# A change to a kernel

A Trainium2 kernel in raw Bass. Each change is traced through the code before it is run; then its result is given, and at the end why.

## The inputs

The reference program's inputs, by name, type and shape:

~~~text
L0_attn_x: float32 [4, 1024, 128]
L0_attn_W_qkv_v: float32 [32, 128]
L0_attn_W_qkv_u: float32 [384, 32]
L0_attn_W_o_v: float32 [32, 128]
L0_attn_W_o_u: float32 [128, 32]
L0_ffn_gate_w1: float32 [128, 128]
L0_ffn_gate_b1: float32 [128]
L0_ffn_gate_w2: float32 [8, 128]
L0_ffn_gate_b2: float32 [8]
L0_ffn_W1: float32 [512, 128]
L0_ffn_b1: float32 [512]
L0_ffn_W2: float32 [128, 512]
L0_ffn_b2: float32 [128]
L0_ffn_TW1: float32 [8, 512, 128]
L0_ffn_Tb1: float32 [8, 512]
L0_ffn_TW2: float32 [8, 128, 512]
L0_ffn_Tb2: float32 [8, 128]
L1_attn_Wq: float32 [128, 128]
L1_attn_Wk: float32 [128, 128]
L1_attn_Wv: float32 [128, 128]
L1_ffn_Wqkv: float32 [6, 128, 3072]
L1_ffn_q_scale: float32 [6, 64]
L1_ffn_k_scale: float32 [6, 64]
L1_ffn_Wo: float32 [6, 1024, 128]
L1_ffn_ln_g: float32 [6, 128]
L1_ffn_ln_b: float32 [6, 128]
L1_ffn_W1: float32 [6, 128, 682]
L1_ffn_b1: float32 [6, 682]
L1_ffn_W2: float32 [6, 341, 128]
L1_ffn_b2: float32 [6, 128]
~~~

## The kernel

This version passes the check below. Parts that the changes do not touch are left out, as marked.

~~~python
from contextlib import ExitStack
import concourse.bass as bass
import numpy as np
from concourse import mybir
F32 = mybir.dt.float32
BF16 = mybir.dt.bfloat16
ALU = mybir.AluOpType
ACT = mybir.ActivationFunctionType
AX_X = mybir.AxisListType.X
P = 128
BATCH, SEQ, DIM = 4, 1024, 128
TOKENS = BATCH * SEQ
TILES = TOKENS // P
TPB = SEQ // P
CH = 512
CHUNKS = TOKENS // CH
HEADS = 16
HD = DIM // HEADS
RANK = 32
FF, EXPERTS = 512, 8
DEPTH, DH, WIN = 6, 64, 32
INNER = HEADS * DH
# ... lines 23 to 25 left out
PARTS = 6
Q_PART = (0, 0, 1, 1, 0, 2)
K_PART = (0, 1, 0, 1, 2, 0)
KROWS = PARTS * HD
GH = 4
GROUPS = BATCH * HEADS // GH
SM_SCALE = 1.0 / float(np.sqrt(np.float32(HD)))
FIRST = 1
def ds(start, n):
    return bass.ds(start, n)
def semaphores(nc, ctx, tag):
# ... lines 37 to 40 left out
    def sem(name, start=FIRST):
        taken.append(nc.alloc_semaphore(f"{tag}_{name}"))
        if start:
            nc.sync.sem_inc(taken[-1], start)
        return taken[-1]
    ctx.callback(clear)
    return sem
# ... lines 48 to 65 left out
def build(nc, A, out_dram):
    with ExitStack() as whole:
        def keep(name, shape, dt=F32):
            return whole.enter_context(nc.sbuf_tensor(name, shape, dt))
# ... lines 70 to 74 left out
        q_parts = nc.dram_tensor("q_parts", [BATCH * P, PARTS, SEQ], BF16, kind="Internal").ap()
        k_parts = nc.dram_tensor("k_parts", [BATCH * P, PARTS, SEQ], BF16, kind="Internal").ap()
        with ExitStack() as ctx:
            loaded = semaphores(nc, ctx, "s0")("loaded", 0)
            with nc.Block() as block:
                @block.sync
                def _(sp):
# ... lines 82 to 85 left out
                def _(dve):
                    nc.vector.memset(ones[:, :], 1.0 / DIM)
                    nc.vector.memset(eps[:, :], EPS)
        with ExitStack() as ctx:
            vals = ctx.enter_context(nc.sbuf_tensor("a1_vals", [P, TILES, HEADS, HD + 1], F32))
# ... lines 91 to 95 left out
        with ExitStack() as ctx:
            vals = ctx.enter_context(nc.sbuf_tensor("a2_vals", [P, TILES, HEADS, HD + 1], F32))
# ... lines 98 to 101 left out
        XS = keep("XS", [P, BATCH * (SEQ + 1)])
        windowed(nc, A, XT, ident, ones, eps, XS)
        last_norm(nc, XT, XS, ones, eps, out_dram)
def project(nc, A, tag, XT, X0, vals, q_parts, k_parts, low_rank):
    with ExitStack() as ctx:
        def sb(name, shape, dt=F32):
            return ctx.enter_context(nc.sbuf_tensor(f"{tag}p_{name}", shape, dt))
        sem = semaphores(nc, ctx, f"{tag}p")
        KD = RANK if low_rank else DIM
        wdown = sb("wdown", [DIM, RANK])
        w = sb("w", [KD, 3 * DIM])
        src = sb("src", [KD, CH])
        part = sb("part", [P, 2, 3, CH], BF16)
# ... lines 115 to 117 left out
        p_v = ctx.enter_context(nc.psum_tensor(f"{tag}p_pv", [P, 4, DIM], F32))
        weights, down, src_ready = sem("weights", 0), sem("down"), sem("src_ready")
        projected, first, rest1 = sem("projected"), sem("first"), sem("rest1")
        second, third, v_ready, v_kept = sem("second"), sem("third"), sem("v_ready"), sem("v_kept")
        stored = [sem("q_stored", 0), sem("k_stored", 0)]
        with nc.Block() as block:
            @block.sync
            def _(sp):
# ... lines 126 to 132 left out
                for c in range(CHUNKS):
                    b, col = c // 2, c % 2 * CH
                    for s, (order, dst) in enumerate(((Q_PART, q_parts), (K_PART, k_parts))):
                        sp.wait_ge(third, 2 * c + s + 1 + FIRST)
                        for g, j in enumerate(order):
                            sp.dma_start(dst[b * P:(b + 1) * P, g, col:col + CH],
                                         part[:, s, j, :]).then_inc(stored[s], 16)
# ... lines 140 to 142 left out
            def _(pe):
                pe.wait_ge(weights, 32 if low_rank else 48)
                with pe.Fori(0, CHUNKS) as c:
# ... lines 146 to 151 left out
                    for s in range(2):
                        nc.tensor.matmul(p_qk[:, s, :], w[:, s * DIM:(s + 1) * DIM], src[:, :],
                                         start=True, stop=True).then_inc(projected, 1)
                    pe.wait_ge(v_kept, c + FIRST)
                    for t in range(4):
                        mm = nc.tensor.matmul(p_v[:, t, :], src[:, t * P:(t + 1) * P],
                                              w[:, 2 * DIM:3 * DIM], start=True, stop=True)
                    mm.then_inc(v_ready, 1)
            @block.scalar
            def _(act):
                with act.Fori(0, CHUNKS) as c:
                    if low_rank:
                        act.wait_ge(down, c + 1 + FIRST)
                        act.wait_ge(v_ready, c + FIRST)
                        nc.scalar.copy(src[:, :], p_src[0:RANK, :]).then_inc(src_ready, 1)
                    else:
                        act.wait_ge(v_ready, c + FIRST)
                        nc.scalar.copy(src[:, :], XT[:, ds(c * CH + X0, CH)]).then_inc(src_ready, 1)
                    act.wait_ge(v_ready, c + 1 + FIRST)
                    nc.scalar.copy(vals[:, ds(c * 4, 4), :, 0:HD],
                                   p_v[:, :, :].rearrange("p t (h d) -> p t h d", h=HEADS)).then_inc(v_kept, 1)
            @block.vector
            def _(dve):
                ones_col = vals[:, :, :, HD:HD + 1].rearrange("p t h o -> p (t h) o")
                nc.vector.memset(ones_col, 1.0)
                for c in range(CHUNKS):
                    for s in range(2):
                        n = 2 * c + s
                        dve.wait_ge(projected, n + 1 + FIRST)
                        if c:
                            dve.wait_ge(stored[s], c * PARTS * 16)
                        nc.vector.tensor_copy(part[:, s, 0, :], p_qk[:, s, :]).then_inc(first, 1)
                        dve.wait_ge(first, n + 1 + FIRST)
                        nc.vector.tensor_tensor(rest[:, s, 0, :], p_qk[:, s, :], part[:, s, 0, :],
                                                ALU.subtract).then_inc(rest1, 1)
                        dve.wait_ge(rest1, n + 1 + FIRST)
                        nc.vector.tensor_copy(part[:, s, 1, :], rest[:, s, 0, :]).then_inc(second, 1)
                        dve.wait_ge(second, n + 1 + FIRST)
# ... lines 190 to 204 stand in the diff
        mrow = sb("mrow", [GH * TPB, 3, P], BF16)
        mrest = sb("mrest", [GH * TPB, P])
        osum = sb("osum", [P, CH])
        rsum = sb("rsum", [P, 4 * GH, 1])
        cmask = sb("cmask", [P, 3, P])
        cmaskb = sb("cmaskb", [P, 3, P], BF16)
        p_s = ctx.enter_context(nc.psum_tensor(f"{tag}_ps", [P, PAIRED, 2, CH], F32))
        p_r = ctx.enter_context(nc.psum_tensor(f"{tag}_pr", [P, 3, CH], F32))
        p_o = ctx.enter_context(nc.psum_tensor(f"{tag}_po", [P, CH], F32))
        if causal:
            steps = [(hq, kt, max(0, kt * P - hq * CH)) for hq in range(2) for kt in range(4 * hq + 4)]
            chunks = [(h, qt, kc, min(CH, (qt + 1) * P - kc * CH)) for qt in range(TPB)
                      for h in range(GH) for kc in range(qt * P // CH + 1)]
        else:
            steps = [(hq, kt, 0) for hq in range(2) for kt in range(TPB)]
# ... lines 220 to 237 stand in the diff
                ring.append(("out", 1))
            if s == NS - 3:
                ring.append(("rows", 0))
        ring += [("none", 0)] * (-len(ring) % 3)
        at = {use: i for i, use in enumerate(ring)}
        def turned(use):
            return p_r[:, at[use] % 3, :].rearrange("p (a h d) -> p a h d", a=4, h=GH)
        def rows_bank():
            return p_r[0:GH * TPB, at["rows", 0] % 3, 0:P]
        operands, consts, m_stored = sem("operands", 0), sem("consts", 0), sem("m_stored", 0)
        maxima, max_read = sem("maxima"), sem("max_read")
        m_all, m_turned, m_lead, m_left, m_mid, m_split = (
            sem("m_all"), sem("m_turned"), sem("m_lead"), sem("m_left"), sem("m_mid"), sem("m_split"))
        scores, exped, weighted = sem("scores"), sem("exped"), sem("weighted", FIRST + 1)
        o_kept, o_turned, o_inv, o_stored = sem("o_kept"), sem("o_turned"), sem("o_inv"), sem("o_stored")
        v_ready, cast, zeroed, ones_set = sem("v_ready"), sem("cast"), sem("zeroed"), sem("ones_set")
        with nc.Block() as block:
# ... lines 255 to 299 stand in the diff
                    h, qt, kc, width = chunks[k]
                    dve.wait_ge(maxima, g * NC + (k + 1) + FIRST)
                    nc.vector.reduce_max(mpart[:, h, qt, kc:kc + 1], p_r[:, at["chunk", k] % 3, 0:width],
                                         AX_X).then_inc(max_read, 1)
                def finish_maxima(g):
                    dve.wait_ge(max_read, (g + 1) * NC + FIRST)
                    nc.vector.tensor_reduce(mcol[:, :], mpart[:, :, :, :].rearrange("p h q c -> p (h q) c"),
                                            AX_X, ALU.max).then_inc(m_all, 1)
                    dve.wait_ge(m_turned, g + 1 + FIRST)
                    rows = rows_bank()
                    nc.vector.tensor_copy(mrow[:, 0, :], rows).then_inc(m_lead, 1)
                    dve.wait_ge(m_lead, g + 1 + FIRST)
                    nc.vector.tensor_tensor(mrest[:, :], rows, mrow[:, 0, :], ALU.subtract).then_inc(m_left, 1)
                    dve.wait_ge(m_left, g + 1 + FIRST)
                    nc.vector.tensor_copy(mrow[:, 1, :], mrest[:, :]).then_inc(m_mid, 1)
                    dve.wait_ge(m_mid, g + 1 + FIRST)
                    nc.vector.tensor_tensor(mrow[:, 2, :], mrest[:, :], mrow[:, 1, :],
                                            ALU.subtract).then_inc(m_split, 1)
                def normalise(u, half, pos):
                    dve.wait_ge(o_turned, u + 2 + FIRST)
                    nc.vector.reciprocal(rsum[:, :, :],
                                         turned(("out", 1 - half))[:, :, :, HD:HD + 1].rearrange("p a h o -> p (a h) o")).then_inc(o_inv, 1)
                    dve.wait_ge(o_inv, u + 2 + FIRST)
                    tile, head = pos
                    dst = attn[:, ds(tile + 4 * half, 4), ds(head * HD, GH * HD)]
                    nc.vector.tensor_tensor(
                        dst.rearrange("p a (h d) -> p a h d", h=GH),
                        turned(("out", 1 - half))[:, :, :, 0:HD],
                        rsum[:, :, :].rearrange("p (a h) o -> p a h o", a=4).broadcast_to([P, 4, GH, HD]),
# ... lines 329 to 349 stand in the diff
                pe.wait_ge(cast, 1 + FIRST)
                pe.wait_ge(ones_set, 1 + FIRST)
                def bank_free(use, g):
                    i = at[use] - 3
                    while ring[i][0] == "none" or g is None and ring[i][0] == "out":
                        i -= 3
                    what, k = ring[i]
                    before = i < 0
                    if g is None:
                        if not before and what == "chunk":
                            pe.wait_ge(max_read, k + 1 + FIRST)
                    elif what == "chunk":
                        pe.wait_ge(max_read, (g if before else g + 1) * NC + k + 1 + FIRST)
                    elif what == "out":
# ... lines 364 to 375 stand in the diff
                    mm.then_inc(maxima, 1)
                def turn_maxima(g):
# ... lines 378 to 412 stand in the diff
                    bank_free(use, g)
                    dst = turned(use)
                    for t in range(4):
# ... lines 416 to 473 stand in the diff
                dst = turned(use)
                for t in range(4):
                    mm = nc.tensor.transpose(dst[:, t, :, :].rearrange("p h d -> p (h d)"),
                                             osum[:, t * P:(t + 1) * P], ident[:, :])
                mm.then_inc(o_turned, 1)
            @block.scalar
            def _(act):
                def rows_of(par, g):
                    act.wait_ge(m_split, g + 1 + FIRST)
                    for j in range(3):
                        r = KROWS + j
                        act.dma_start(QS[r:r + 1, par, :, :].rearrange("p h t -> p (h t)")
                                      .rearrange("p (r c) -> p r c", c=P),
                                      mrow[:, j, :]).then_inc(m_stored, 16)
                def keep_out(u, before):
# ... lines 489 to 514 stand in the diff
    with ExitStack() as ctx:
        def sb(name, shape, dt=F32):
            return ctx.enter_context(nc.sbuf_tensor(f"{tag}f_{name}", shape, dt))
        sem = semaphores(nc, ctx, f"{tag}f")
        stage = sb("stage", [P, CH])
        turned = sb("turned", [P, CH])
        low = sb("low", [RANK, CH])
        wdown = sb("wdown", [DIM, RANK])
        wup = sb("wup", [RANK, DIM])
        resid, sq, sd = sb("resid", [P, CH]), sb("sq", [P, CH]), sb("sd", [P, CH])
        p_t = ctx.enter_context(nc.psum_tensor(f"{tag}f_pt", [P, CH], F32))
        p_low = ctx.enter_context(nc.psum_tensor(f"{tag}f_plow", [P, CH], F32))
        p_y = ctx.enter_context(nc.psum_tensor(f"{tag}f_py", [P, CH], F32))
        stat = ctx.enter_context(nc.psum_tensor(f"{tag}f_stat", [P, 2, CH], F32))
        ln = {k: sem(f"ln_{k}") for k in ("resid", "mean", "sq", "var", "sd", "inv", "cent", "out")}
        weights, staged, t_done, t_kept, low_done, low_kept, y_done = (
            sem("weights", 0), sem("staged"), sem("t_done"), sem("t_kept"), sem("low_done"), sem("low_kept"),
            sem("y_done"))
        with nc.Block() as block:
            if low_rank:
                @block.sync
                def _(sp):
# ... lines 537 to 539 left out
            def _(pe):
                if low_rank:
                    pe.wait_ge(weights, 32)
                with pe.Fori(0, CHUNKS) as c:
                    pe.wait_ge(staged, c + 1 + FIRST)
                    pe.wait_ge(ln["resid"], c + FIRST)
                    for t in range(4):
                        mm = nc.tensor.transpose(p_t[:, t * P:(t + 1) * P], stage[:, t * P:(t + 1) * P],
                                                 ident[:, :])
                    mm.then_inc(t_done, 1)
# ... lines 550 to 558 left out
            def _(act):
                with act.Fori(0, CHUNKS) as c:
                    if low_rank:
                        act.wait_ge(t_done, c + 1 + FIRST)
                        nc.scalar.copy(turned[:, :], p_t[:, :]).then_inc(t_kept, 1)
                        act.wait_ge(low_done, c + 1 + FIRST)
                        nc.scalar.copy(low[:, :], p_low[0:RANK, :]).then_inc(low_kept, 1)
                    layer_norm_act(nc, act, stat, sd, eps, ln, c)
            @block.vector
            def _(dve):
                with dve.Fori(0, CHUNKS) as c:
# ... lines 570 to 578 left out
def expert_ffn(nc, A, XT, X0, ones, eps):
    WC = 2 * FF + FF // P + 1
    B1, B2 = 2 * FF, 2 * FF + FF // P
    with ExitStack() as ctx:
        def sb(name, shape, dt=F32):
            return ctx.enter_context(nc.sbuf_tensor(f"ffn_{name}", shape, dt))
        sem = semaphores(nc, ctx, "ffn")
# ... lines 586 to 592 left out
        xb = sb("xb", [P, SEQ])
# ... lines 594 to 603 left out
        p_y = ctx.enter_context(nc.psum_tensor("ffn_py", [P, CH], F32))
        stat = ctx.enter_context(nc.psum_tensor("ffn_stat", [P, 2, CH], F32))
        ln = {k: sem(f"ln_{k}") for k in ("resid", "mean", "sq", "var", "sd", "inv", "cent", "out")}
        weights, x_in, h_done, h_sum, h_tot, h_mean, g_done, gated, merged_s = (
            sem("weights", 0), sem("x_in"), sem("h_done"), sem("h_sum"), sem("h_tot"), sem("h_mean"),
            sem("g_done"), sem("gated"), sem("merged"))
        u_done, u_kept, y_done = sem("u_done"), sem("u_kept"), sem("y_done")
        with nc.Block() as block:
            @block.sync
            def _(sp):
# ... lines 614 to 618 left out
            def _(pe):
                pe.wait_ge(weights, 96)
                with pe.Fori(0, BATCH) as b:
# ... lines 622 to 633 left out
                    for half in range(2):
# ... lines 635 to 645 left out
                        for f in range(4):
                            mm = nc.tensor.matmul(p_y[:, :], merged[:, FF + f * P:FF + (f + 1) * P],
                                                  u[:, f, :], start=f == 0, stop=f == 3)
                        mm.then_inc(y_done, 1)
                        layer_norm_pe(nc, pe, stat, ones, resid, sq, ln, b * 2 + half)
            @block.scalar
            def _(act):
                act.wait_ge(weights, 96)
                with act.Fori(0, BATCH) as b:
# ... lines 655 to 668 left out
            def _(dve):
                dve.wait_ge(weights, 96)
                with dve.Fori(0, BATCH) as b:
                    dve.wait_ge(u_done, b * 8 + FIRST)
                    nc.vector.tensor_copy(xb[:, :], XT[:, ds(b * SEQ + X0, SEQ)]).then_inc(x_in, 1)
# ... lines 674 to 676 left out
                    nc.vector.tensor_scalar(hmean[:, :], ones[:, :], htot[:, 0:1], float(DIM) / SEQ, ALU.mult,
# ... lines 678 to 688 left out
                    for half in range(2):
# ... lines 690 to 694 left out
                        layer_norm_dve(nc, dve, stat, resid, sq, sd, XT[:, ds(b * SEQ + (X0 + half * CH), CH)],
                                       ln, b * 2 + half)
def windowed(nc, A, XT, ident, ones, eps, XS):
    PAIR = 2 * P
    PPL = TOKENS // PAIR
    PPB = SEQ // PAIR
    PAIRS = DEPTH * PPL
    BCOLS = SEQ + 1
    KCH = [(0, P), (P, 2 * P), (2 * P, DI)]
    QH = 4
    with ExitStack() as ctx:
        def sb(name, shape, dt=F32):
            return ctx.enter_context(nc.sbuf_tensor(f"w_{name}", shape, dt))
        sem = semaphores(nc, ctx, "w")
# ... lines 709 to 716 left out
        rot = sb("rot", [P, 4, SEQ])
# ... lines 718 to 747 left out
        probs = sb("probs", [P, 4, 2, QH, 2 * WIN])
        probsT = sb("probsT", [P, 4, 2, QH, 2, WIN])
        V = sb("V", [P, 2, INNER])
# ... lines 751 to 760 left out
        p_r = [ctx.enter_context(nc.psum_tensor(f"w_pr{j}", [P, 2, PAIR], F32)) for j in range(3)]
        p_c = ctx.enter_context(nc.psum_tensor("w_pc", [P, 2, PAIR], F32))
        UNIT_BANK = (p_r[2], p_r[0], p_r[1], p_r[2], p_r[0], p_r[1], p_r[2], p_r[0])
        N2_BANK = p_r[1]
        T_BANK = p_r[2]
        F_BANK = (p_r[0], p_r[1], p_r[2])
        RK_BANK = (p_r[0], p_r[1], p_r[2], p_r[0])
        V_BANK = (p_r[1], p_r[2], p_r[0], p_r[1])
# ... lines 769 to 777 left out
        LOADS = ("consts", "wk", "wq", "wv", "wo", "w1", "w2", "vecs", "vcarry", "vshift")
        S = {k: sem(k, 0) for k in LOADS}
        S.update({k: sem(k) for k in (
# ... lines 781 to 784 left out
            *(f"{k}{j}" for k in ("rk", "kt") for j in range(4)),
# ... lines 786 to 788 left out
        S["x2"] = sem("x2", FIRST + PPL)
        def col(m):
            return m % PPL * PAIR + m % PPL // PPB
        with nc.Block() as block:
            @block.sync
            def _(sp):
                sp.dma_start(rot[:, :, :], A["c_rot"]).then_inc(S["consts"], 16)
                sp.dma_start(ksum[:, :, :], A["c_wmask"]).then_inc(S["consts"], 16)
                sp.dma_start(qT[:, 0:4, :], A["c_headcast"]).then_inc(S["consts"], 16)
                sp.dma_start(headsum[:, :, :], A["c_headsum"]).then_inc(S["consts"], 16)
                for dst, name in ((notfirst, "c_notfirst"), (center, "c_center"), (scales, "w_scales")):
                    sp.dma_start(dst[:, :], A[name]).then_inc(S["consts"], 16)
# ... lines 801 to 813 left out
                def carry_v(m):
                    sp.wait_ge(S["valued"], m + FIRST)
                    sp.dma_start(Vp[0:WIN, 0, :], V[P - WIN:P, 1, :]).then_inc(S["vcarry"], 16)
                def shift_v(m):
                    sp.wait_ge(S["vk1"], m + 1 + FIRST)
                    sp.dma_start(Vp[WIN:P, 0, :], V[0:P - WIN, 0, :]).then_inc(S["vshift"], 16)
                    sp.dma_start(Vp[0:WIN, 1, :], V[P - WIN:P, 0, :]).then_inc(S["vshift"], 16)
                    sp.wait_ge(S["vk3"], m + 1 + FIRST)
                    sp.dma_start(Vp[WIN:P, 1, :], V[0:P - WIN, 1, :]).then_inc(S["vshift"], 16)
                load_k(0), load_q(0), load_v(0), load_o(0), load_1(0), load_2(0)
                sp.wait_ge(S["cleared"], 1 + FIRST)
                for l in range(DEPTH):
# ... lines 826 to 838 left out
                    with sp.Fori(0, PPL - 3) as i:
# ... lines 840 to 852 left out
            def _(pool):
                for tile in (V, Vp):
# ... lines 855 to 858 left out
                pool.wait_ge(S["consts"], 7 * 16)
                def table(tab, a, m, done):
                    lo = m % PPB * PAIR
                    at = m // PPL * 4 + 2 * a
                    nc.gpsimd.tensor_tensor(
                        tab[:, :, :], rot[:, 2 * a:2 * a + 2, ds(lo, PAIR)],
                        scales[:, ds(at, 2)].unsqueeze(2).broadcast_to([P, 2, PAIR]), ALU.mult).then_inc(S[done], 1)
# ... lines 866 to 896 left out
                def scale_probs(g, m):
                    pool.wait_ge(S[f"rden{g}"], m + 1 + FIRST)
                    p = probs[:, g, :, :, :].rearrange("p t c j -> p (t c) j")
# ... lines 900 to 925 left out
                with nc.Fori(0, PAIRS - 4, engines=bass.OrderedEngineSet([pool.engine]), hint_back_edge=True) as i:
# ... lines 927 to 931 left out
            def _(pe):
                def unit(u, m):
# ... lines 934 to 944 left out
                    for j in range(2):
                        f = (u % 4 * 2 + j) * P
                        mm = nc.tensor.matmul(UNIT_BANK[u][:, j, :], w[:, f:f + P], XS[:, ds(col(m), PAIR)],
                                              start=True, stop=True)
                    mm.then_inc(S[f"unit{u}"], 1)
                def norms(m):
                    pe.wait_ge(S["sq7"], m + 1 + FIRST)
                    for a in (1, 0):
                        for j in range(2):
                            for c in range(QH):
                                u = 4 * (1 - a) + 2 * j + c // 2
                                mm = nc.tensor.matmul(N2_BANK[32 * c:32 * c + 32, a, :], headsum[:, j, :],
                                                      sq[:, u, c % 2, :], start=j == 0, stop=j == 1,
                                                      skip_group_check=True)
                    mm.then_inc(S["n2"], 1)
                def turn_norms(m):
                    pe.wait_ge(S["n2c"], m + 1 + FIRST)
                    pe.wait_ge(S["sq6"], m + 1 + FIRST)
                    for a in range(2):
                        for t in range(2):
                            mm = nc.tensor.transpose(T_BANK[:, a, t * P:(t + 1) * P], n2[:, a, t * P:(t + 1) * P],
                                                     ident[:, :])
                    mm.then_inc(S["nturned"], 1)
                def turn_back(m, after_ffn):
# ... lines 969 to 972 left out
                    for t in range(2):
                        mm = nc.tensor.transpose(p_c[:, 0, t * P:(t + 1) * P],
                                                 three[:, t, :, :].rearrange("p a h -> p (a h)"), ident[:, :])
                    mm.then_inc(S["kturned"], 1)
                def spread_norms(m, after_ffn):
                    pe.wait_ge(S["rkb"], m + 1 + FIRST)
                    for k in range(4):
# ... lines 980 to 985 left out
                        for j in range(2):
                            mm = nc.tensor.matmul(RK_BANK[k][:, j, :], headcast[:, 2 * k + j, :],
                                                  rkb[:, :], start=True, stop=True)
                        mm.then_inc(S[f"rk{k}"], 1)
# ... lines 990 to 1000 left out
                def scores(m):
# ... lines 1002 to 1009 left out
                    for c in range(QH):
                        for gl in range(2):
                            b = 4 * gl + c
                            for t in range(2):
                                for w in range(4):
                                    q0 = t * P + w * WIN
                                    for e in range(2):
                                        r = slice(64 * e, 64 * e + 64)
                                        mm = nc.tensor.matmul(
# ... lines 1019 to 1021 left out
                def values(m):
                    pe.wait_ge(S["vshift"], m * 48 + 48)
                    pe.wait_ge(S["ex3"], m + 1 + FIRST)
                    for gl in range(2):
                        pe.wait_ge(S[f"pt{gl}"], m + 1 + FIRST)
                        pe.wait_ge(S[f"pt{2 + gl}"], m + 1 + FIRST)
                        for c in range(QH):
                            b = 4 * gl + c
                            for t in range(2):
                                for blk in range(2):
                                    for e in range(2):
                                        f = (2 * b + e) * DH
                                        for w in range(4):
                                            r = slice(32 * w, 32 * w + 32)
                                            mm = nc.tensor.matmul(
# ... lines 1037 to 1041 left out
                def mix(m, has_next):
# ... lines 1043 to 1047 left out
                    for p in range(HEADS // 2):
                        mm = nc.tensor.matmul(p_c[:, 0, :], wo[:, p, :], oT[:, p, :, :].rearrange("p t q -> p (t q)"),
# ... lines 1050 to 1058 left out
                def ffn_in(m, late, attend):
                    pe.wait_ge(S["w1"], m // PPL * 16 + 16)
                    pe.wait_ge(S["xn"], m + 1 + FIRST)
                    for what, k, bank, at in FFN:
# ... lines 1063 to 1071 left out
                        mm = nc.tensor.matmul(F_BANK[bank][0:hi - lo, at, :], w1[:, off + lo:off + hi],
# ... lines 1073 to 1075 left out
                def ffn_out(m, late):
# ... lines 1077 to 1080 left out
                    for k, (lo, hi) in enumerate(KCH):
                        mm = nc.tensor.matmul(p_c[:, 1, :], w2[0:hi - lo, k, :], hid[0:hi - lo, k, :],
# ... lines 1083 to 1131 left out
            def _(act):
# ... lines 1133 to 1138 left out
                def exps(g, t, m):
# ... lines 1140 to 1142 left out
                    for c in range(QH):
                        op = nc.scalar.activation(probs[:, g, t, c, :], s_of(g)[:, t, c, :], ACT.Exp,
                                                  bias=nm[:, g, t, c:c + 1],
                                                  scale=scale_of(g)[:, t, c:c + 1])
# ... lines 1147 to 1178 left out
                def keep_out(m):
                    act.wait_ge(S["valued"], m + 1 + FIRST)
                    act.wait_ge(S["y"], m + FIRST)
                    for w in range(4):
                        op = nc.scalar.copy(oT[:, :, :, w * WIN:(w + 1) * WIN], o_of(w))
                    op.then_inc(S["ok"], 1)
# ... lines 1185 to 1443 left out
def last_norm(nc, XT, XS, ones, eps, out_dram):
    with ExitStack() as ctx:
        def sb(name, shape, dt=F32):
            return ctx.enter_context(nc.sbuf_tensor(f"last_{name}", shape, dt))
        sem = semaphores(nc, ctx, "last")
# ... lines 1449 to 1485 left out
    before = np.where(c[None, :] < r[:, None], f32(-1e30), f32(0))
# ... lines 1487 to 1511 left out
    scale = (base[None, :] ** power[:, None]).astype(f32)
# ... lines 1513 to 1515 left out
    place = np.arange(P) % DH
# ... lines 1517 to 1537 left out
    place = np.arange(P) % DH
# ... lines 1539 to 1578 left out
~~~

## The check

Each version is built for the chip and then run in the instruction-level simulator with its race detector on. The run must end, and the outputs must be finite and agree with the reference within bounds. A version can fail by a data race, a semaphore race, a deadlock, NaN or inf, wrong values, a read of memory that it has not written, or a refusal by the build. The simulator fills memory that was never written with NaN and refuses most reads of bytes that still belong to an earlier tile. The race detector takes semaphore waits and drains, with what follows from them, as order. Queue order serves between TensorE's matmuls and transposes, except in the row-tile case below; on another engine it does not order a compute instruction's write after an earlier compute instruction's read, whatever the distance. It also counts as data races, when nothing orders them, two engines on one PSUM bank and 32-partition quadrant, reads included; two matmuls from different row tiles of one tiling mode into one bank and quadrant; and two Pool instructions in which different Q7 cores both read or both write the same 16 partitions, the cores being counted from each operand's start partition. A wait on an engine's compute instruction covers its earlier compute instructions. Most reads of SBUF or PSUM bytes last written under another tensor's name are refused, padding included.

## Change 1, to the kernel above

~~~diff
--- before.py
+++ after.py
@@ -190,15 +190,15 @@
                         nc.vector.tensor_tensor(part[:, s, 2, :], rest[:, s, 0, :], part[:, s, 1, :],
                                                 ALU.subtract).then_inc(third, 1)
 def attention(nc, A, tag, vals, attn, q_parts, k_parts, ident, causal):
-    PAIRED = 2
+    PAIRED, BUFS = 2, 3
     with ExitStack() as ctx:
         def sb(name, shape, dt=F32):
             return ctx.enter_context(nc.sbuf_tensor(f"{tag}_{name}", shape, dt))
         sem = semaphores(nc, ctx, f"{tag}")
-        QS = sb("QS", [P, 2, GH, SEQ], BF16)
-        KS = sb("KS", [P, 2, GH, SEQ], BF16)
-        KZ = sb("KZ", [P, 2, GH, SEQ], BF16)
-        V = [sb(f"V{i}", [P, TPB, GH, 32]) for i in range(2)]
+        QS = sb("QS", [P, BUFS, GH, SEQ], BF16)
+        KS = sb("KS", [P, BUFS, GH, SEQ], BF16)
+        norows = sb("norows", [3, GH, SEQ], BF16)
+        V = [sb(f"V{i}", [P, TPB, GH, 32]) for i in range(BUFS)]
         probs = sb("probs", [P, 2, GH, CH])
         mpart = sb("mpart", [P, GH, TPB, 2])
         mcol = sb("mcol", [P, GH * TPB])
@@ -220,18 +220,19 @@
             chunks = [(h, qt, kc, CH) for qt in range(TPB) for h in range(GH) for kc in range(2)]
         NS, NC = len(steps), len(chunks)
         ends = [s for s in range(NS) if s == NS - 1 or steps[s + 1][0] != steps[s][0]]
-        room = [CH - c0 for _, _, c0 in steps[:NS - 3]]
+        turn_steps = [NS - 2, NS - 1, *range(NS - 2)]
+        room = [CH - steps[s][2] for s in turn_steps[:NS - 1]]
         need = [width + 64 for *_, width in chunks]
-        first_chunk, done, k = [0], 0, 0
-        for s in range(NS - 3):
-            while k < NC and (done + need[k] / 2) * sum(room) <= sum(need) * sum(room[:s + 1]):
+        share, done, k = {}, 0, 0
+        for i, s in enumerate(turn_steps):
+            first = k
+            while k < NC and i < NS - 1 and (done + need[k] / 2) * sum(room) <= sum(need) * sum(room[:i + 1]):
                 done += need[k]
                 k += 1
-            first_chunk.append(k if s < NS - 4 else NC)
-        first_chunk += [NC] * 3
+            share[s] = range(first, k if i != NS - 2 else NC)
         ring = []
-        for s in range(NS):
-            ring += [("chunk", k) for k in range(first_chunk[s], first_chunk[s + 1])]
+        for s in turn_steps:
+            ring += [("chunk", k) for k in share[s]]
             if s == 1:
                 ring.append(("out", 0))
             if s == ends[0] + 1:
@@ -255,45 +256,47 @@
             @block.sync
             def _(sp):
                 sp.dma_start(cmask[:, :, :], A["c_causal"]).then_inc(consts, 16)
-                sp.wait_ge(zeroed, 5 + FIRST)
+                sp.wait_ge(zeroed, 4 + FIRST)
                 qg = q_parts.rearrange("(g h d) j t -> g (d j) h t", h=GH, d=HD)
                 kg = k_parts.rearrange("(g h d) j t -> g (d j) h t", h=GH, d=HD)
-                def load(g, par):
-                    for h in range(GH):
-                        sp.dma_start(QS[0:KROWS, par, h, :], qg[g, :, h, :]).then_inc(operands, 16)
-                        sp.dma_start(KZ[0:KROWS, par, h, :], kg[g, :, h, :]).then_inc(operands, 16)
-                        sp.dma_start(KS[0:KROWS, par, h, :], kg[g, :, h, :]).then_inc(operands, 16)
-                load(0, 0)
-                load(1, 1)
-                for g in range(2, GROUPS + 1):
-                    sp.wait_ge(scores, 2 * NS * (g - 1) + FIRST)
-                    load(g % GROUPS, g % 2)
+                def load(g, b):
+                    sp.dma_start(QS[0:KROWS, b, :, :], qg[g, :, :, :]).then_inc(operands, 16)
+                    sp.dma_start(KS[0:KROWS, b, :, :], kg[g, :, :, :]).then_inc(operands, 16)
+                    sp.dma_start(QS[KROWS:KROWS + 3, b, :, :], norows[:, :, :]).then_inc(operands, 16)
+                for g in range(BUFS):
+                    load(g, g)
+                for g in range(BUFS, GROUPS + 1):
+                    sp.wait_ge(scores, 2 * NS * (g - BUFS + 1) + FIRST)
+                    load(g % GROUPS, g % BUFS)
             @block.gpsimd
             def _(pool):
-                def copy(g, par):
+                def copy(g, b):
                     src = vals[:, ds(g // 4 * TPB, TPB), ds(g % 4 * GH, GH), :]
-                    nc.gpsimd.tensor_copy(V[par][:, :, :, 0:HD + 1], src).then_inc(v_ready, 1)
+                    nc.gpsimd.tensor_copy(V[b][:, :, :, 0:HD + 1], src).then_inc(v_ready, 1)
                 nc.gpsimd.memset(KS[:, :, :, :], 0.0).then_inc(zeroed, 1)
-                nc.gpsimd.memset(V[0][:, :, :, :], 0.0).then_inc(v_ready, 1)
-                nc.gpsimd.memset(V[1][:, :, :, :], 0.0).then_inc(v_ready, 1)
-                pool.wait_ge(v_ready, 2 + FIRST)
-                copy(0, 0)
-                copy(1, 1)
-                with pool.Fori(0, GROUPS // 2 - 1) as i:
-                    for par in range(2):
-                        g = i * 2 + par
+                for b in range(BUFS):
+                    nc.gpsimd.memset(V[b][:, :, :, :], 0.0).then_inc(v_ready, 1)
+                pool.wait_ge(v_ready, BUFS + FIRST)
+                for b in range(BUFS):
+                    copy(b, b)
+                with pool.Fori(0, GROUPS // BUFS - 1) as i:
+                    for b in range(BUFS):
+                        g = i * BUFS + b
                         pool.wait_ge(weighted, (g + 1) * NS + 1 + FIRST)
-                        copy(g + 2, par)
+                        copy(g + BUFS, b)
+                for g in range(GROUPS // BUFS * BUFS - BUFS, GROUPS - BUFS):
+                    pool.wait_ge(weighted, (g + 1) * NS + 1 + FIRST)
+                    copy(g + BUFS, g % BUFS)
             @block.vector
             def _(dve):
                 nc.vector.memset(QS[:, :, :, :], 0.0).then_inc(zeroed, 1)
-                nc.vector.memset(KZ[:, :, :, :], 0.0).then_inc(zeroed, 1)
+                nc.vector.memset(norows[:, :, :], 0.0)
                 nc.vector.memset(mpart[:, :, :, :], NEG).then_inc(zeroed, 1)
                 nc.vector.memset(osum[:, :], 1.0)
                 nc.vector.memset(p_o[:, :], 1.0).then_inc(ones_set, 1)
+                dve.wait_ge(zeroed, 3 + FIRST)
+                nc.vector.memset(KS[32:64, :, :, :], -1.0).then_inc(zeroed, 1)
                 dve.wait_ge(zeroed, 4 + FIRST)
-                nc.vector.memset(KS[32:64, :, :, :], -1.0).then_inc(zeroed, 1)
-                dve.wait_ge(zeroed, 5 + FIRST)
                 dve.wait_ge(consts, 16)
                 nc.vector.tensor_copy(cmaskb[:, :, :], cmask[:, :, :]).then_inc(cast, 1)
                 def half_max(k, g):
@@ -329,21 +332,28 @@
                         ALU.mult).then_inc(o_stored, 1)
                 def place(g):
                     return g // 4 * TPB, g % 4 * GH
+                def step(s, g, v):
+                    if s == 2:
+                        normalise(g * 2 - 1, 1, place((g + (GROUPS - 1)) % GROUPS))
+                    if s == ends[0] + 2:
+                        normalise(g * 2, 0, place(g))
+                    for k in share[s]:
+                        half_max(k, v + 1)
+                    if s == NS - 3:
+                        finish_maxima(v + 1)
                 for k in range(NC):
                     half_max(k, 0)
                 finish_maxima(0)
-                with dve.Fori(0, GROUPS // 2) as i:
-                    for par in range(2):
-                        g = i * 2 + par
-                        for s in range(NS):
-                            if s == 2:
-                                normalise(g * 2 - 1, 1, place((g + (GROUPS - 1)) % GROUPS))
-                            if s == ends[0] + 2:
-                                normalise(g * 2, 0, place(g))
-                            for k in range(first_chunk[s], first_chunk[s + 1]):
-                                half_max(k, g + 1)
-                            if s == NS - 3:
-                                finish_maxima(g + 1)
+                for s in (NS - 2, NS - 1):
+                    for k in share[s]:
+                        half_max(k, 1)
+                for s in range(NS - 2):
+                    step(s, 0, 0)
+                with dve.Fori(0, (GROUPS - 1) // BUFS) as i:
+                    for b in range(BUFS):
+                        v = i * BUFS + (b + 1)
+                        for s in turn_steps:
+                            step(s, v - 1 if s >= NS - 2 else v, v)
                 normalise(GROUPS * 2 - 1, 1, place(GROUPS - 1))
             @block.tensor
             def _(pe):
@@ -364,12 +374,12 @@
                         pe.wait_ge(o_stored, g * 2 + k + 1 + FIRST)
                     else:
                         pe.wait_ge(m_split, g + 1 + FIRST)
-                def max_chunk(k, par):
+                def max_chunk(k, b):
                     h, qt, kc, width = chunks[k]
                     bank = at["chunk", k] % 3
                     diag = causal and kc * CH + width == (qt + 1) * P
-                    mm = nc.tensor.matmul(p_r[:, bank, 0:width], QS[:, par, h, qt * P:(qt + 1) * P],
-                                          KZ[:, par, h, kc * CH:kc * CH + width], start=True, stop=True)
+                    mm = nc.tensor.matmul(p_r[:, bank, 0:width], QS[:, b, h, qt * P:(qt + 1) * P],
+                                          KS[:, b, h, kc * CH:kc * CH + width], start=True, stop=True)
                     if diag:
                         mm = nc.tensor.matmul(p_r[:, bank, width - P:width], cmaskb[:, 0, :],
                                               cmaskb[:, 1, :], start=False, stop=True, skip_group_check=True)
@@ -378,35 +388,32 @@
                     pe.wait_ge(m_all, g + 1 + FIRST)
                     bank_free(("rows", 0), g - 1)
                     nc.tensor.transpose(rows_bank(), mcol[:, :], ident[:, :]).then_inc(m_turned, 1)
-                def score(s, g, par, pair):
+                def score(s, g, b, pair):
                     hq, kt, c0 = steps[s]
                     q0 = hq * CH + c0
                     diag = causal and kt * P >= hq * CH
                     for e in range(2):
                         h = 2 * pair + e
-                        mm = nc.tensor.matmul(p_s[:, pair, e, c0:CH], KS[:, par, h, kt * P:(kt + 1) * P],
-                                              QS[:, par, h, q0:(hq + 1) * CH], start=True, stop=True)
+                        mm = nc.tensor.matmul(p_s[:, pair, e, c0:CH], KS[:, b, h, kt * P:(kt + 1) * P],
+                                              QS[:, b, h, q0:(hq + 1) * CH], start=True, stop=True)
                     if diag:
                         for e in range(2):
                             mm = nc.tensor.matmul(p_s[:, pair, e, c0:c0 + P], cmaskb[:, 0, :],
                                                   cmaskb[:, 2, :], start=False, stop=True,
                                                   skip_group_check=True)
                     mm.then_inc(scores, 1)
-                def next_score(s, g, par, pair):
+                def next_score(s, g, b, pair):
                     if s < NS - 1:
-                        score(s + 1, g, par, pair)
+                        score(s + 1, g, b, pair)
                     else:
-                        score(0, g + 1, 1 - par, pair)
-                def weigh(s, g, par, part, parts):
+                        score(0, g + 1, (b + 1) % BUFS, pair)
+                def weigh(s, b):
                     hq, kt, c0 = steps[s]
-                    width = (CH - c0) // parts
-                    cols = slice(c0 + part * width, c0 + (part + 1) * width)
                     for h in range(GH):
-                        mm = nc.tensor.matmul(p_o[32 * h:32 * h + 32, cols], V[par][:, kt, h, :],
-                                              probs[:, s % 2, h, cols], start=kt == 0 and part == 0, stop=s in ends,
+                        mm = nc.tensor.matmul(p_o[32 * h:32 * h + 32, c0:CH], V[b][:, kt, h, :],
+                                              probs[:, s % 2, h, c0:CH], start=kt == 0, stop=s in ends,
                                               skip_group_check=True)
-                    if part == parts - 1:
-                        mm.then_inc(weighted, 1)
+                    mm.then_inc(weighted, 1)
                 def turn_out(u, which, g):
                     pe.wait_ge(o_kept, u + 2 + FIRST)
                     use = ("out", which)
@@ -416,58 +423,73 @@
                         mm = nc.tensor.transpose(dst[:, t, :, :].rearrange("p h d -> p (h d)"),
                                                  osum[:, t * P:(t + 1) * P], ident[:, :])
                     mm.then_inc(o_turned, 1)
-                pe.wait_ge(operands, 2 * 3 * GH * 16)
+                def step(s, g, b, v, vb):
+                    hq, kt, c0 = steps[s]
+                    todo = list(share[s])
+                    pe.wait_ge(exped, g * (2 * NS) + (2 * s + 1) + FIRST)
+                    if s == NS - 2:
+                        pe.wait_ge(operands, (v + 2) * 48)
+                    if s == NS - 1:
+                        pe.wait_ge(m_stored, (g + 2) * 48)
+                    for k in todo[0:2]:
+                        bank_free(("chunk", k), v)
+                    next_score(s, g, b, 0)
+                    for k in todo[0:2]:
+                        max_chunk(k, vb)
+                    pe.wait_ge(exped, g * (2 * NS) + 2 * s + 2 + FIRST)
+                    if s == 0:
+                        pe.wait_ge(v_ready, g + (BUFS + 1) + FIRST)
+                    if kt == 0:
+                        pe.wait_ge(o_kept, g * 2 + hq + FIRST)
+                    for k in todo[2:3]:
+                        bank_free(("chunk", k), v)
+                    next_score(s, g, b, 1)
+                    for k in todo[2:3]:
+                        max_chunk(k, vb)
+                    weigh(s, b)
+                    for k in todo[3:]:
+                        bank_free(("chunk", k), v)
+                        max_chunk(k, vb)
+                    if s == 1:
+                        turn_out(g * 2 - 1, 0, g)
+                    if s == ends[0] + 1:
+                        turn_out(g * 2, 1, g)
+                    if s == NS - 3:
+                        turn_maxima(v + 1)
+                pe.wait_ge(operands, 48)
                 for k in range(NC):
                     bank_free(("chunk", k), None)
                     max_chunk(k, 0)
                 pe.wait_ge(m_all, 1 + FIRST)
                 bank_free(("rows", 0), None)
                 nc.tensor.transpose(rows_bank(), mcol[:, :], ident[:, :]).then_inc(m_turned, 1)
+                pe.wait_ge(operands, 2 * 48)
+                for s in (NS - 2, NS - 1):
+                    for k in share[s]:
+                        bank_free(("chunk", k), 0)
+                        max_chunk(k, 1)
                 pe.wait_ge(m_stored, 48)
                 for pair in range(PAIRED):
                     score(0, 0, 0, pair)
-                with nc.Fori(0, GROUPS // 2, engines=bass.OrderedEngineSet([pe.engine]), hint_back_edge=True) as i:
-                    for par in range(2):
-                        g = i * 2 + par
-                        for s in range(NS):
-                            hq, kt, c0 = steps[s]
-                            todo = list(range(first_chunk[s], first_chunk[s + 1]))
-                            parts = 2 if c0 == 0 else 1
-                            pe.wait_ge(exped, g * (2 * NS) + (2 * s + 1) + FIRST)
-                            if s == 0:
-                                pe.wait_ge(operands, (g + 2) * (3 * GH * 16))
-                            if s == NS - 1:
-                                pe.wait_ge(m_stored, (g + 2) * 48)
-                            for k in todo[0:2]:
-                                bank_free(("chunk", k), g)
-                            next_score(s, g, par, 0)
-                            for k in todo[0:2]:
-                                max_chunk(k, 1 - par)
-                            pe.wait_ge(exped, g * (2 * NS) + 2 * s + 2 + FIRST)
-                            if s == 0:
-                                pe.wait_ge(v_ready, g + 3 + FIRST)
-                            if kt == 0:
-                                pe.wait_ge(o_kept, g * 2 + hq + FIRST)
-                            for k in todo[2:3]:
-                                bank_free(("chunk", k), g)
-                            next_score(s, g, par, 1)
-                            for k in todo[2:3]:
-                                max_chunk(k, 1 - par)
-                            weigh(s, g, par, 0, parts)
-                            for k in todo[3:4]:
-                                bank_free(("chunk", k), g)
-                                max_chunk(k, 1 - par)
-                            if parts == 2:
-                                weigh(s, g, par, 1, parts)
-                            for k in todo[4:]:
-                                bank_free(("chunk", k), g)
-                                max_chunk(k, 1 - par)
-                            if s == 1:
-                                turn_out(g * 2 - 1, 0, g)
-                            if s == ends[0] + 1:
-                                turn_out(g * 2, 1, g)
-                            if s == NS - 3:
-                                turn_maxima(g + 1)
+                for s in range(NS - 2):
+                    step(s, 0, 0, 0, 1)
+                with nc.Fori(0, (GROUPS - 1) // BUFS, engines=bass.OrderedEngineSet([pe.engine]),
+                             hint_back_edge=True) as i:
+                    for b in range(BUFS):
+                        v = i * BUFS + (b + 1)
+                        for s in turn_steps:
+                            if s >= NS - 2:
+                                step(s, v - 1, b, v, (b + 2) % BUFS)
+                            else:
+                                step(s, v, (b + 1) % BUFS, v, (b + 2) % BUFS)
+                for s in (NS - 2, NS - 1):
+                    kt = steps[s][1]
+                    g = GROUPS - 1
+                    pe.wait_ge(exped, g * (2 * NS) + 2 * s + 2 + FIRST)
+                    if s < NS - 1:
+                        for pair in range(PAIRED):
+                            next_score(s, g, g % BUFS, pair)
+                    weigh(s, g % BUFS)
                 pe.wait_ge(o_kept, GROUPS * 2 + 1 + FIRST)
                 use = ("out", 0)
                 pe.wait_ge(m_split, GROUPS + 1 + FIRST)
@@ -489,26 +511,29 @@
                     act.wait_ge(weighted, before + 1 + FIRST)
                     act.wait_ge(o_turned, u + 1 + FIRST)
                     nc.scalar.copy(osum[:, :], p_o[:, :]).then_inc(o_kept, 1)
+                def step(s, g, b):
+                    hq, kt, c0 = steps[s]
+                    if s == NS - 2:
+                        rows_of((b + 1) % BUFS, g + 1)
+                    for pair in range(PAIRED):
+                        if pair == 1 and s == 0:
+                            keep_out(g * 2 - 1, g * NS)
+                        if pair == 1 and s == ends[0] + 1:
+                            keep_out(g * 2, g * NS + ends[0] + 1)
+                        act.wait_ge(scores, g * (2 * NS) + 2 * s + pair + 1 + FIRST)
+                        if pair == 0:
+                            act.wait_ge(weighted, g * NS + s + FIRST)
+                        nc.scalar.activation(probs[:, s % 2, 2 * pair:2 * pair + 2, c0:CH],
+                                             p_s[:, pair, :, c0:CH], ACT.Exp,
+                                             scale=SM_SCALE).then_inc(exped, 1)
                 act.wait_ge(ones_set, 1 + FIRST)
                 rows_of(0, 0)
-                with act.Fori(0, GROUPS // 2) as i:
-                    for par in range(2):
-                        g = i * 2 + par
+                for s in range(NS):
+                    step(s, 0, 0)
+                with act.Fori(0, (GROUPS - 1) // BUFS) as i:
+                    for b in range(BUFS):
                         for s in range(NS):
-                            hq, kt, c0 = steps[s]
-                            if s == NS - 2:
-                                rows_of(1 - par, g + 1)
-                            for pair in range(PAIRED):
-                                if pair == 1 and s == 0:
-                                    keep_out(g * 2 - 1, g * NS)
-                                if pair == 1 and s == ends[0] + 1:
-                                    keep_out(g * 2, g * NS + ends[0] + 1)
-                                act.wait_ge(scores, g * (2 * NS) + 2 * s + pair + 1 + FIRST)
-                                if pair == 0:
-                                    act.wait_ge(weighted, g * NS + s + FIRST)
-                                nc.scalar.activation(probs[:, s % 2, 2 * pair:2 * pair + 2, c0:CH],
-                                                     p_s[:, pair, :, c0:CH], ACT.Exp,
-                                                     scale=SM_SCALE).then_inc(exped, 1)
+                            step(s, i * BUFS + (b + 1), (b + 1) % BUFS)
                 keep_out(GROUPS * 2 - 1, GROUPS * NS)
                 act.wait_ge(m_stored, (GROUPS + 1) * 48)
 def finish(nc, A, tag, XT, X0, attn, ident, ones, eps, low_rank):
~~~

### Trace

1. The hunks, in order.
 - Hunk 1: `BUFS = 3`. QS, KS and V go from 2 to 3 slots, KZ goes, and `norows` [3, 4, 1024] bf16 arrives.
 - Hunk 2: chunks are shared over `turn_steps` (NS-2, NS-1, 0..NS-3), so `share` and `ring` change (p_r banks).
 - Hunk 3: SP loads become 3 DMAs (`operands` +48 per load), three loads go out up front, Pool rotates three V slots, and `zeroed` counts 4.
 - Hunk 4: DVE gets `step` and a turn index v.
 - Hunk 5: `max_chunk` reads KS in place of KZ.
 - Hunk 6: `score` and `next_score` take a slot; `weigh` is no longer split.
 - Hunk 7: PE has a prologue, five trips of three turns, and a tail.
 - Hunk 8: ACT does group 0, then 15 groups.

2. Constants. GROUPS = 64/4 = 16 and KROWS = 48. Causal: NS = 12, NC = 48, ends = [3, 11]. Otherwise NS = 16, NC = 64, ends = [7, 15]. `(GROUPS - 1) // BUFS` = 5, so v runs 1..15 exactly.

3. Space. QS, KS and KZ took 48 KiB; QS, KS and `norows` take 24 + 24 + 8 = 56. V grows by 4 KiB. Attention then needs about 90 KiB, beside vals at 18, and attn and XT at roughly 16 each. That is far below the 208 KiB limit. PSUM stays at 4 + 3 + 1 = 8 banks.

4. Does `max_chunk` on KS give the same maxima? KS rows 48..63 hold -1, so QS rows 48..50 must be zero at that time. `load` writes them from `norows`, and rows 51..63 are zero from the QS memset. `rows_of` fills 48..50 only after `m_split`, which follows every max chunk of the group. The values agree.

5. Who writes `norows` before SP reads it? `nc.vector.memset(norows[:, :, :], 0.0)` has no increment, but the later DVE memset of KS[32:64] increments `zeroed`. SP waits `4 + FIRST`, and a wait on an engine's compute instruction covers its earlier compute ones. The count is Pool KS 1, QS 2, mpart 3, KS[32:64] 4. The -1 memset itself waits for 3, so it follows Pool's zeroing. Closed.

6. Share and ring. At i = NS-2 (s = NS-4) the share runs to NC; at i = NS-1 the loop does not run and the range is empty, so no chunk is lost or doubled. Ring order equals PE order: chunks of NS-2 and NS-1 first, out 0 after s = 1, out 1 after ends[0]+1, rows last. For a wrapped "rows", `bank_free` waits `m_split` at v+1+FIRST, which `finish_maxima(v)` of the previous turn supplies. DVE takes chunks in the same order. No cycle is seen here.

7. V slots. `v_ready` gets 3 memsets and 3 copies, and PE at group 0 waits 4 + FIRST, the memsets plus copy(0). The Fori runs 4 trips, g = 0..11, copying 3..14; the tail takes g = 12, copying 15 into slot 0 = 15 % 3. Each copy waits `weighted` at (g+1)*NS+1+FIRST; that semaphore starts at FIRST+1, so all NS weighings of g are done. Closed.

8. SP reuse of a slot. Load g waits `scores` at 2*NS*(g-2)+FIRST, all scores of group g-3, the slot's previous owner. Those scores follow its max chunks on PE, and PE had waited for `m_stored` before scoring that group. The overwrite is ordered.

9. `operands` in the steady state. Turn v waits `(v + 2) * 48` at s = NS-2, needing loads 0..v+1. Could load v+2 already be in flight and fill the count? It needs all 2*NS scores of group v-1, and at that wait step NS-1 of group v-1 is not yet scored. So exactly (v+2)*48 can have been posted: v = 1 gives 144, v = 8 gives 480, v = 15 gives 816 = 17*48. Exact.

10. `operands` at the start. `for g in range(BUFS): load(g, g)` issues nine DMAs with no wait between them, all `.then_inc(operands, 16)`. PE then does `pe.wait_ge(operands, 48)` and reads QS and KS slot 0, and later `pe.wait_ge(operands, 2 * 48)` before slot 1. Nine increments of 16, totalling 144, may be outstanding at the first wait. Which three meet 48?

11. Test of step 10. The Trainium skill's page on DMA says completion is not FIFO per issuing engine, and that two DMAs in flight on one semaphore can pass a wait before the earlier has landed. A small three-partition `norows` transfer uses few engines, while the 48-partition ones use 16, so later completions can mix with earlier ones. Queue order on SP therefore does not save it. The old code waited `2 * 3 * GH * 16`, the whole of both loads issued, so its count was met only one way. Here 48 can be met by increments of loads 1 or 2 while KS slot 0 is still being written. Nothing else orders PE after load 0, since `cast` and `ones_set` are DVE increments. This stays open: a wait that different increments can meet.

12. `m_stored`. `rows_of(0, 0)` gives 48, and PE waits 48 before scoring. ACT's next `rows_of` follows exps that need those scores, so only one set is in flight. At s = NS-1, PE waits (g+2)*48, matching `rows_of` for g+1. The last is 17*48. Closed.

13. PE slots. In the trip with b, v % 3 = (b+1) % 3, max chunks use (b+2) % 3 = (v+1) % 3, and the late steps of group v-1 use b. `next_score` moves to (b+1) % 3. The tail does steps NS-2 and NS-1 of group 15, scores NS-1 once, and starts no group 16; ACT consumes exactly 16 groups. Counts match.

14. WAR on mpart. Group v+1's first chunk maxima come after `finish_maxima(v)`, whose wait on `m_turned` passes through PE's wait on `m_all`. The earlier read is ordered. Dropping the split in `weigh` leaves p_o columns c0..CH written once per head, with start only at kt = 0.

15. Operand legality. `qg[g, :, :, :]` is 48 rows by 4 by 1024, with (d j) a uniform stride of 1024 in DRAM, and the SBUF side puts partitions in dim 0. The KS[32:64] memset starts on a quadrant. Nothing is refused.

16. Weighing. Slots, ring, V, stored maxima and steady loads close. The one open fault is the opening `operands` waits for 48 and 96 while nine DMAs share the semaphore. It is met at PE's first instructions after its constant waits. The forecast is a semaphore race there; the same gap seen as a data race on QS or KS slot 0 is second. A pass would require same-queue DMA completions to be counted as ordered.

Verdict before the run: it fails with a semaphore race (chance of passing: 22 in 100).

### Result

The version failed with a semaphore race.

~~~text
SemaphoreRace: PE (I-1945) waits for semaphore $100 a1_operands >= 48, which can be met by SP (I-471) (incremented it to 16), SP (I-472) (incremented it to 32), SP (I-473) (incremented it to 48) and also by SP (I-477) (incremented it to 112), SP (I-478) (incremented it to 128), SP (I-479) (incremented it to 144): on hardware the wait may pass after either.
~~~

## Why change 1 failed

Another version passed the same check. Against the failing version (the hunks that bear on the fault; 2 others are left out):

~~~diff
--- before.py
+++ after.py
@@ -245,7 +245,8 @@
             return p_r[:, at[use] % 3, :].rearrange("p (a h d) -> p a h d", a=4, h=GH)
         def rows_bank():
             return p_r[0:GH * TPB, at["rows", 0] % 3, 0:P]
-        operands, consts, m_stored = sem("operands", 0), sem("consts", 0), sem("m_stored", 0)
+        operands = [sem(f"operands{b}", 0) for b in range(BUFS)]
+        consts, m_stored = sem("consts", 0), sem("m_stored", 0)
         maxima, max_read = sem("maxima"), sem("max_read")
         m_all, m_turned, m_lead, m_left, m_mid, m_split = (
             sem("m_all"), sem("m_turned"), sem("m_lead"), sem("m_left"), sem("m_mid"), sem("m_split"))
@@ -260,9 +261,9 @@
                 qg = q_parts.rearrange("(g h d) j t -> g (d j) h t", h=GH, d=HD)
                 kg = k_parts.rearrange("(g h d) j t -> g (d j) h t", h=GH, d=HD)
                 def load(g, b):
-                    sp.dma_start(QS[0:KROWS, b, :, :], qg[g, :, :, :]).then_inc(operands, 16)
-                    sp.dma_start(KS[0:KROWS, b, :, :], kg[g, :, :, :]).then_inc(operands, 16)
-                    sp.dma_start(QS[KROWS:KROWS + 3, b, :, :], norows[:, :, :]).then_inc(operands, 16)
+                    sp.dma_start(QS[0:KROWS, b, :, :], qg[g, :, :, :]).then_inc(operands[b], 16)
+                    sp.dma_start(KS[0:KROWS, b, :, :], kg[g, :, :, :]).then_inc(operands[b], 16)
+                    sp.dma_start(QS[KROWS:KROWS + 3, b, :, :], norows[:, :, :]).then_inc(operands[b], 16)
                 for g in range(BUFS):
                     load(g, g)
                 for g in range(BUFS, GROUPS + 1):
@@ -456,14 +457,14 @@
                         turn_out(g * 2, 1, g)
                     if s == NS - 3:
                         turn_maxima(v + 1)
-                pe.wait_ge(operands, 48)
+                pe.wait_ge(operands[0], 48)
                 for k in range(NC):
                     bank_free(("chunk", k), None)
                     max_chunk(k, 0)
                 pe.wait_ge(m_all, 1 + FIRST)
                 bank_free(("rows", 0), None)
                 nc.tensor.transpose(rows_bank(), mcol[:, :], ident[:, :]).then_inc(m_turned, 1)
-                pe.wait_ge(operands, 2 * 48)
+                pe.wait_ge(operands[1], 48)
                 for s in (NS - 2, NS - 1):
                     for k in share[s]:
                         bank_free(("chunk", k), 0)
~~~

Three loads are issued with no wait between them (`for g in range(BUFS): load(g, g)`). Each is three DMAs with `.then_inc(operands, 16)`, so nine DMAs and 144 counts can be in flight. PE first waits `pe.wait_ge(operands, 48)` and then reads slot 0. The message says load 0's increments (I-471 to I-473) or load 2's (I-477 to I-479) can meet 48.

The message decides the case; the Trainium skill's DMA page agrees that DMAs in flight on one semaphore can fill each other's count. Its engine rule suggests k = 3 for a three-partition `norows` DMA on SP. Then 13 of its 16 counts are posted at once, 39 for three such DMAs, before any data lands.

The original kernel also put two loads on one semaphore, but PE's first wait was `2 * 3 * GH * 16` = 384, everything then issued.

The repair gives each slot `operands[b]`, and PE waits 48 on `operands[0]`, then 48 on `operands[1]`. Load 3, the next on slot 0, waits for all of group 0's scores, so only load 0 can meet the first 48. This is a cure. A chip could be harmed: PE could multiply slot 0 before its data lands.

The trace in hindsight. The forecast was right. Step 11 decided it, from the nine DMAs that step 10 counted. Step 12's last figure, 17 * 48, holds for the last `rows_of` and ACT's closing wait; PE's own last `m_stored` wait, at g = 14, is 16 * 48. The recount gives 384 for the old first wait, 144 for the three loads and 816 = 17 * 48 for the last steady wait, as steps 9 to 12 use them. Step 11 allows load 1 as well as load 2 to fill the count; the message names only load 2. The `2 * 48` wait of step 16 has the same form, but the message does not name it (not run). Step 3's sizes for attn and XT rest on left-out lines. The passing version settles steps 4 to 8 and 12 to 15 for the simulator only, since its printed hunks keep that code.

To carry over. When a change issues more DMA loads up front on one shared semaphore, check that each wait's count equals everything that can have been issued by then, apart from increments ordered after the ones it counts; otherwise give each buffer slot its own semaphore.
